# Layer stack, top-8 correlation attention, normalisation and block-quantised projection

A Trainium2 kernel in raw Bass, and a series of changes to it. Each change is traced through the code, then its result is given.

The kernel first runs a layer stack of `DEPTH` = 4 layers on `H` in nine slots, alternating between the two column halves, and then sends 16 row blocks `row(n)` of `X` through a pipeline of steps whose stages lag by up to `LAG` = 4 steps. The tensor engine does the matmuls and transposes, ScalarE the activations and PSUM copies, the Vector engine the elementwise work, GpSimd the `hnc` copies, bias adds and part of the quantisation, and the sync queue the DMAs. The five instruction streams are ordered only by explicit semaphores, and each one that is waited on counts one kind of event (a DMA counts 16), so a wait for a number means that so many counts are complete. `Chain` counts an engine's own instructions where one must wait for an earlier one of the same engine. Quantisation works in the scratch pieces `VB` and `MB`, with block scales in two halves of `qs` and the result in `xq`, which the tensor engine transposes.

## The inputs

The reference program's inputs, by name, type and shape:

~~~text
x: float32 [32, 64, 512]
ctx_4096: float32 [32, 64, 512]
L0_attn_Win: float32 [64, 512]
L0_attn_bin: float32 [64]
L0_attn_ln1_w: float32 [4, 64]
L0_attn_ln1_b: float32 [4, 64]
L0_attn_phz_re: float32 [4, 64]
L0_attn_phz_im: float32 [4, 64]
L0_attn_lc_re: float32 [4, 64]
L0_attn_lc_im: float32 [4, 64]
L0_attn_sc_lin: float32 [4, 64]
L0_attn_ln2_w: float32 [4, 64]
L0_attn_ln2_b: float32 [4, 64]
L0_attn_W1: float32 [4, 256, 64]
L0_attn_b1: float32 [4, 256]
L0_attn_W2: float32 [4, 64, 256]
L0_attn_b2: float32 [4, 64]
L0_attn_lnl_w: float32 [64]
L0_attn_lnl_b: float32 [64]
L0_attn_Wout: float32 [512, 64]
L0_attn_bout: float32 [512]
L0_ffn_weight: float32 [512, 512]
L0_ffn_bias: float32 [512]
~~~

## The kernel

This version passes the check below. Parts that the changes do not touch are left out, as marked.

~~~python
from contextlib import ExitStack
import concourse.bass as bass
import numpy as np
from concourse import mybir
ALU = mybir.AluOpType
ACT = mybir.ActivationFunctionType
AX_X = mybir.AxisListType.X
F32 = mybir.dt.float32
BF16 = mybir.dt.bfloat16
I32 = mybir.dt.int32
P = 128
NB = 32
L = 64
V = 512
D = 64
F = 256
DEPTH = 4
EPS = 1e-5
ROWS = NB * L
PAIRS = ROWS // P
HC = ROWS // 2
SEQ = HC // L
N = 512
VC = V // P
BLK = 32
NBLK = V // BLK
TOP = 8
NG = VC * 2
FIRST = 6
LAG = 4
WROW = PAIRS - VC
TINY = 2.0 ** -100
MAGIC = 1.5 * 2.0 ** 22
SELECTED = -3.0e38
PICKED = -2.9e38
(CY_A, CY_B, CY_N, XQ_B, XW_A, XW_B, XW_N, IC_A, IC_B, OI_A, OI_B, OI_N, IDENT, CENTER, MEAN) = range(15)
NMAT = 15
def correlation_matrices():
    t = np.arange(L, dtype=np.float64)
    def forms(w):
        yr, yi = np.cos(np.outer(w, t)), -np.sin(np.outer(w, t))
        y = np.stack([yr, yr + yi, yi - yr], 1).reshape(-1, L)
        x = np.stack([yr + yi, yr, yi], 1).reshape(-1, L)
        c, s = 2 / L * np.cos(np.outer(w, t)), 2 / L * np.sin(np.outer(w, t))
        corr = np.stack([c - s, s, c], 1).reshape(-1, L)
        back = np.stack([c + s, -s, c], 1).reshape(-1, L)
        return y, x, corr, back
# ... lines 48 to 59 left out
    def into(a, b):
        m = np.zeros((P, P))
        m[:L, :L], m[L:, L:] = a.T, b.T
        return m
    def rest(c, n):
        m = np.zeros((P, P))
        for s in range(2):
            m[s * L:(s + 1) * L, s * 32:(s + 1) * 32] = c.T
            m[s * L:(s + 1) * L, 64 + s * 32:96 + s * 32] = n.T
        return m
# ... lines 70 to 78 left out
NVEC = 12
BIN, LNL_W, LNL_B = (NVEC * DEPTH + k for k in range(3))
NCOLS = NVEC * DEPTH + 3
T_COS, T_SIN, T_COSG, T_SING, T_R, T_INIT = (k * L for k in range(6))
T_VEC = T_INIT + 2
T_LEN = T_VEC + 7
CTX_RING = 4
SLOTS = 2 * DEPTH
class Chain:
    def __init__(self, eng, sem):
        self.eng, self.sem, self.base, self.n, self.start = eng, sem, 0, 0, 0
    def __call__(self, ins):
        ins.then_inc(self.sem, 1)
        self.n += 1
        return self.base + self.n
    def wait(self, mark):
        self.eng.wait_ge(self.sem, mark)
    def then_wait(self, ins):
        self.wait(self(ins))
    def enter(self, turn, per):
        self.start += self.n
        self.base, self.n, self.per = self.start + per * turn, 0, per
    def leave(self, turns):
        assert self.n == self.per, (self.n, self.per)
        self.start += self.per * turns
        self.base, self.n = self.start, 0
def build(nc, xT, x, ctx_in, consts_in, winT, w1T, w2T, woutT, cols, wq_in, rows, out):
    with ExitStack() as stack:
        def sb(name, shape, dt=F32):
            return stack.enter_context(nc.sbuf_tensor(name, shape, dt))
        def sem(name):
            return stack.enter_context(nc.semaphore(name))
        ps = stack.enter_context(nc.psum_tensor("ps", [P, 8 * N], F32))
        def bank(b):
            return ps[:, b * N:(b + 1) * N]
        ctxf = sb("ctxf", [P, PAIRS * 3 * N])
        X = sb("X", [P, PAIRS * N])
        big = sb("big", [P, 16 * N])
        H = sb("H", [P, HC])
        consts = sb("consts", [P, NMAT * P])
        ident_bf = sb("ident_bf", [P, P], BF16)
        ctx_ring = sb("ctx_ring", [P, CTX_RING * N])
        win_sb = sb("win_sb", [P, VC * D])
        w1z = sb("w1z", [P, 2 * F])
        w2_all = sb("w2_all", [P, DEPTH * 2 * D])
# ... lines 124 to 128 left out
        tab = sb("tab", [P, DEPTH * T_LEN])
        cur = sb("cur", [P, T_LEN])
        curm = sb("curm", [P, 7])
        bc = sb("bc", [P, 1 + 8 + VC])
        sm = sb("sm", [P, 24 * DEPTH])
        eps = sb("eps", [P, 1])
        hnc = sb("hnc", [P, 2 * P])
        lnv = sb("lnv", [P, 3 * 2 * 8])
        m8 = sb("m8", [P, 2 * NG * TOP])
        g8 = sb("g8", [P, NG * TOP])
        den = sb("den", [P, 2 * NG])
        qs = sb("qs", [P, 2 * 2 * NBLK])
        qa = sb("qa", [P, NBLK])
# ... lines 142 to 144 left out
        def piece(k, n=1):
            return big[:, k * N:(k + n) * N]
# ... lines 147 to 149 left out
        SQ_LAST, RS_LAST = piece(13), piece(14)
        SQ, RS, XN = ([piece(8 + 2 * k + c) for c in range(2)] for k in range(3))
        VB, MB = piece(14), piece(15)
        HB = [bank(b) for b in (4, 5, 2, 0)]
        HB_LAST = [bank(b) for b in (4, 7, 4, 7)]
        XC = [bank(3), bank(1)]
        PQ = piece(0, 2)
        CR = [piece(2 + k) for k in range(2)]
        CRR, G, WM, WN, WT = (piece(4 + k) for k in range(5))
        PW = [piece(9 + k) for k in range(3)]
        JUNK = piece(12)
        def mat(k):
            return consts[:, k * P:(k + 1) * P]
# ... lines 163 to 168 left out
        s_passed = sem("s_passed")
        (s_zero, s_eps, s_mag, s_tanh, s_winc, s_bc, s_idb, s_winmm, s_h, s_sq1, s_var1, s_rs1, s_xn1, s_silu, s_h2,
         s_xc, s_sq2, s_var2, s_rs2, s_xn2, s_w2c, s_hidmm, s_act, s_mlp, s_cform, s_fe, s_hn) = (
            sem(n) for n in ("s_zero", "s_eps", "s_mag", "s_tanh", "s_winc", "s_bc", "s_idb", "s_winmm", "s_h",
                             "s_sq1", "s_var1", "s_rs1", "s_xn1", "s_silu", "s_h2", "s_xc", "s_sq2", "s_var2",
                             "s_rs2", "s_xn2", "s_w2c", "s_hidmm", "s_act", "s_mlp", "s_cform", "s_fe", "s_hn"))
        s_amax, s_scaled, s_magic, s_rnd, s_qd, s_qt, s_qe = (
            [sem(f"{n}_{k}") for k in "wx"]
            for n in ("s_amax", "s_scaled", "s_magic", "s_rnd", "s_qd", "s_qt", "s_qe"))
        (s_xb, s_xblate, s_hnc, s_y, s_q, s_pq, s_c, s_ce, s_m8, s_d, s_g, s_mr, s_wm, s_rden, s_wn, s_wt, s_wte,
         s_w, s_pw, s_o, s_x2b, s_f, s_store) = (
            sem(n) for n in ("s_xb", "s_xblate", "s_hnc", "s_y", "s_q", "s_pq", "s_c", "s_ce", "s_m8", "s_d",
                             "s_g", "s_mr", "s_wm", "s_rden", "s_wn", "s_wt", "s_wte", "s_w", "s_pw", "s_o",
                             "s_x2b", "s_f", "s_store"))
        s_sum = [sem(f"s_sum{k}") for k in range(3)]
        s_rstd = [sem(f"s_rstd{k}") for k in range(2)]
        s_ln = [sem(f"s_ln{k}") for k in range(3)]
        def pair_rows(t, k, g):
            return t[bass.ts(k + g * (PAIRS // 2), P), :]
        def row(n):
            return X[:, bass.ts(n, N)]
        def slot_loop(eng, slot, chain=None, per=0):
            slot(0, 0, 0, "layer", False)
            slot(1, 0, 1, "layer", True)
            with eng.Fori(1, DEPTH) as l:
                if chain:
                    chain.enter(l - 1, per)
                for s in range(2):
                    slot(2 * l + s, l, s, "layer", True)
            if chain:
                chain.leave(DEPTH - 1)
            slot(SLOTS, DEPTH, 0, "last", True)
        def stage_loop(eng, step, chain=None, per=0):
            for n in range(2, FIRST):
                step(n, n, n % 2, n // 2)
            with eng.Fori(FIRST // 2, PAIRS // 2) as k:
                if chain:
                    chain.enter(k - FIRST // 2, per)
                for g in range(2):
                    step(None, 2 * k + g, g, k)
            if chain:
                chain.leave((PAIRS - FIRST) // 2)
            for n in range(PAIRS, PAIRS + LAG):
                step(n, n, n % 2, n // 2)
        def runs(at, lag):
            return at is None or lag <= at < PAIRS + lag
        def later(at, lag):
            return at is None or lag < at < PAIRS + lag
        assert FIRST > LAG + 1 - 1 and FIRST % 2 == 0 and PAIRS % 2 == 0
        block = stack.enter_context(nc.Block())
        @block.sync
        def _(sp):
            sp.dma_start(raw[:, :], cols).then_inc(s_cols, 16)
            sp.dma_start(win_sb[:, :].rearrange("p (c d) -> p c d", c=VC),
                         winT.rearrange("(c p) d -> p c d", p=P)).then_inc(s_win_in, 16)
            sp.dma_start(consts[:, IDENT * P:], consts_in[:, IDENT * P:]).then_inc(s_mats, 16)
            for cc in range(2):
                for g in range(2):
                    k = 2 * cc + g
                    sp.dma_start(piece(4 * k, 4).rearrange("p (c r) -> p c r", c=VC),
                                 xT.rearrange("(c p) r -> p c r", p=P)[:, :, g * HC + cc * N:g * HC + (cc + 1) * N]
                                 ).then_inc(s_xt[k], 16)
            sp.dma_start(consts[:, 0:IDENT * P], consts_in[:, 0:IDENT * P]).then_inc(s_consts, 16)
            for r in range(2):
                sp.dma_start(ctx_ring[:, r * N:(r + 1) * N], pair_rows(ctx_in, r // 2, r % 2)).then_inc(s_ctx[r], 16)
            sp.dma_start(w2_all[:, :].rearrange("p (l d) -> p l d", d=D),
                         w2T.rearrange("(l p) d -> p l d", p=P)).then_inc(s_w2_in, 16)
            sp.wait_ge(s_zero, 2)
            def layer_weights(l):
                for g in range(2):
                    sp.dma_start(w1z[g * D:(g + 1) * D, g * F:(g + 1) * F],
                                 w1T[bass.ts(l, D), :]).then_inc(s_wl, 16)
            layer_weights(0)
            sp.dma_start(X[:, WROW * N:].rearrange("p (t k) -> p t k", t=VC),
                         wq_in.rearrange("(t p) k -> p t k", p=P)).then_inc(s_wq_in, 16)
            for r in range(2, 4):
                sp.dma_start(ctx_ring[:, r * N:(r + 1) * N], pair_rows(ctx_in, r // 2, r % 2)).then_inc(s_ctx[r], 16)
            for g in range(2):
                sp.dma_start(woz[g * D:(g + 1) * D, g * V:(g + 1) * V], woutT).then_inc(s_wout_in, 16)
            sp.dma_start(rows_sb[:, :], rows.partition_broadcast(P)).then_inc(s_rows, 16)
            def load_x(k0, k1, s):
                for g in range(2):
                    sp.dma_start(X[:, :].rearrange("p (k g c) -> p k g c", g=2, c=V)[:, k0:k1, g, :],
                                 x[g * HC + k0 * P:g * HC + k1 * P, :].rearrange("(k p) c -> p k c", p=P)
                                 ).then_inc(s, 16)
            load_x(0, WROW // 2, s_x)
            with sp.Fori(1, DEPTH) as l:
                for r in range(CTX_RING):
                    sp.wait_ge(s_cform, 3 * (CTX_RING * l + r + 1 - CTX_RING))
                    sp.dma_start(ctx_ring[:, r * N:(r + 1) * N],
                                 pair_rows(ctx_in, 2 * l + r // 2, r % 2)).then_inc(s_ctx[r], 16)
                sp.wait_ge(s_mlp, 2 * l)
                layer_weights(l)
            sp.wait_ge(s_qt[0], VC)
            load_x(WROW // 2, PAIRS // 2, s_xlate)
            with sp.Fori(0, PAIRS // 2) as k:
                for g in range(2):
                    sp.wait_ge(s_ln[2], 2 * k + g + 1)
                    sp.dma_start(pair_rows(out, k, g), row(2 * k + g)).then_inc(s_store, 16)
            sp.wait_ge(s_store, 16 * PAIRS)
        @block.tensor
        def _(pe):
# ... lines 271 to 281 left out
                    for g in range(2):
                        last = mm(ps[g * D:(g + 1) * D, cc * N:(cc + 1) * N], win_sb[:, c * D:(c + 1) * D],
                                  piece(4 * (2 * cc + g) + c), start=(c == 0), stop=(c == VC - 1))
                last.then_inc(s_winmm, 1)
            pe.wait_ge(s_consts, 16)
            pe.wait_ge(s_idb, 1)
            def y_stage(at, n, u):
                if at == 0:
                    pe.wait_ge(s_wout_in, 32)
                    pe.wait_ge(s_rs1, SLOTS + 1)
                pe.wait_ge(s_hnc, n + 1)
                if later(at, 0):
                    pe.wait_ge(s_sum[0], n)
                mm(bank(0), hnc[:, u * P:(u + 1) * P], woz[:, u * V:(u + 1) * V], start=True, stop=True
                   ).then_inc(s_y, 1)
            def q_stage(at, n):
                pe.wait_ge(s_ln[0], n + 1)
                for b, w in enumerate((XW_A, XQ_B)):
                    if runs(at, 2):
                        pe.wait_ge(s_pw, 3 * n - 4 + b)
                    mm(bank(5 + b), mat(w), row(n), start=True, stop=True).then_inc(s_q, 1)
            def corr_stage(at, n):
                pe.wait_ge(s_pq, 2 * n + 2)
                if later(at, 0):
                    pe.wait_ge(s_ce, n)
                for j in range(VC):
                    for b, w in ((0, IC_A), (1, IC_B)):
                        last = mm(ps[:, 2 * N + j * P:2 * N + (j + 1) * P],
                                  PQ[:, b * N + j * P:b * N + (j + 1) * P], mat(w), start=(b == 0), stop=(b == 1))
                last.then_inc(s_c, 1)
            def slot(m, l, s, first, second):
                def context(*tiles):
                    if first == "layer":
                        for t in tiles:
                            r = 2 * s + t // 3
                            if t % 3 == 0:
                                pe.wait_ge(s_ctx[r], 16 * l + 16)
                            if not (isinstance(m, int) and m == 0 and t < 2):
                                pe.wait_ge(s_fe, 6 * m + t - 1)
                            mm(bank(6 + t % 2), mat((CY_A, CY_B, CY_N)[t % 3]), ctx_ring[:, r * N:(r + 1) * N],
                               start=True, stop=True).then_inc(s_cform, 1)
                o = 1 - s
                early = first == "last"
                hb, hs = (HB_LAST, hid_last) if early else (HB, hid)
                if second:
                    pe.wait_ge(s_h2, m)
                    if not (isinstance(m, int) and m < 2):
                        pe.wait_ge(s_h, m)
                    mm(XC[o], mat(CENTER), H[:, o * N:(o + 1) * N], start=True, stop=False,
                       skip_group_check=True).then_inc(s_xc, 1)
                if first:
                    pe.wait_ge(s_sq1, m + 1)
                    mm(bank(0), mat(MEAN), SQ[s], start=True, stop=True).then_inc(s_var1, 1)
                context(0)
                if second:
                    pe.wait_ge(s_sq2, m)
                    mm(bank(2), mat(MEAN), SQ[o], start=True, stop=True).then_inc(s_var2, 1)
                context(1, 2)
                if early:
                    y_stage(0, 0, 0)
                if second and s == 1:
                    pe.wait_ge(s_wl, 32 * l + 32)
                for q in range(4):
                    if second:
                        if q == 0:
                            pe.wait_ge(s_xn2, m)
                        if early and q == 2:
                            q_stage(0, 0)
                        if early and q >= 2:
                            pe.wait_ge(s_act, 4 * m + q - 5)
                        mm(hb[q], w1z[:, q * P:(q + 1) * P], XN[o], start=True, stop=True).then_inc(s_hidmm, 1)
                context(3)
                context(4)
                if early:
                    corr_stage(0, 0)
                    y_stage(1, 1, 1)
                if first == "layer" and s == 1:
                    transposes(0, l + 1, bank(4))
                if second:
                    pe.wait_ge(s_act, 4 * m)
                    pe.wait_ge(s_w2c, l + 1 if s == 1 else l)
                    for j in range(2):
                        for g in range(2):
                            last = mm(XC[o][g * D:(g + 1) * D, :], w2c[:, j * D:(j + 1) * D], hs[2 * g + j],
                                      start=False, stop=(j == 1), skip_group_check=True)
                    last.then_inc(s_mlp, 1)
                context(5)
            def transposes(which, count, to):
                pe.wait_ge(s_qd[which], count)
                dst = to.bitcast(BF16)
                for c in range(VC):
                    last = nc.tensor.transpose(dst[:, c * P:(c + 1) * P], xq[:, c * P:(c + 1) * P], ident_bf[:, :])
                last.then_inc(s_qt[which], 1)
            def step(at, n, u, k):
                if runs(at, 0) and at != 1:
                    y_stage(at, n, u)
                if runs(at, 4):
                    if runs(at, 2):
                        pe.wait_ge(s_wte, n - 1)
                    transposes(1, n - 3, bank(3))
                if runs(at, 2):
                    if at == 2:
                        pe.wait_ge(s_rs1, SLOTS + 2)
                    if later(at, 2):
                        pe.wait_ge(s_sum[1], n - 2)
                    for b, w in enumerate((OI_A, OI_B, OI_N)):
                        pe.wait_ge(s_pw, 3 * n - 5 + b)
                        last = mm(bank(4), mat(w), PW[b], start=(b == 0), stop=(b == 2))
                    last.then_inc(s_o, 1)
                if runs(at, 4):
                    if at == LAG:
                        pe.wait_ge(s_qe[0], VC)
                    pe.wait_ge(s_qe[1], n - 3)
                    if later(at, 4):
                        pe.wait_ge(s_sum[2], n - 4)
                    for c in range(VC):
                        last = mm(bank(1), xqT[:, c * P:(c + 1) * P], wqT[:, c * V:(c + 1) * V],
                                  start=(c == 0), stop=(c == VC - 1))
                    last.then_inc(s_f, 1)
                if runs(at, 0):
                    q_stage(at, n)
                if at == 1:
                    pe.wait_ge(s_sq1, SLOTS + 2)
                    mm(bank(4), mat(MEAN), SQ_LAST, start=True, stop=True).then_inc(s_var1, 1)
                if runs(at, 1):
                    pe.wait_ge(s_wn, n)
                    for j in range(VC):
                        last = nc.tensor.transpose(ps[:, 3 * N + j * P:3 * N + (j + 1) * P],
                                                   WN[:, j * P:(j + 1) * P], mat(IDENT))
                    last.then_inc(s_wt, 1)
                if runs(at, 0):
                    corr_stage(at, n)
                if runs(at, 1):
                    pe.wait_ge(s_wte, n)
                    for b, w, to in ((0, XW_A, 7), (1, XW_B, 5), (2, XW_N, 6)):
                        if b == 0 and later(at, 1):
                            pe.wait_ge(s_pw, 3 * n - 5)
                        mm(bank(to), mat(w), WT, start=True, stop=True).then_inc(s_w, 1)
            slot_loop(pe, slot)
            step(1, 1, 1, 0)
            stage_loop(pe, step)
        @block.scalar
        def _(act):
# ... lines 425 to 432 left out
            chain = Chain(act, s_actc)
            def squares(k, par, m):
                st = lnv[:, (2 * k + par) * 8:(2 * k + par + 1) * 8]
                act.wait_ge(s_sum[k], m + 1)
                chain.then_wait(nc.scalar.mul(st[:, 1:2], st[:, 0:1], -1.0 / V))
                act.sem_inc(s_passed, 1)
                return chain(a(JUNK, row(m), ACT.Square, bias=st[:, 1:2], accum_out=st[:, 2:3]))
            def inverse_root(k, par, mark):
                st = lnv[:, (2 * k + par) * 8:(2 * k + par + 1) * 8]
                chain.wait(mark)
                chain.then_wait(a(st[:, 3:4], st[:, 2:3], ACT.Ln, bias=eps[:, :], scale=1.0 / V))
                return a(st[:, 4:5], st[:, 3:4], ACT.Exp, scale=-0.5)
            def statistics(k, par, m):
                return inverse_root(k, par, squares(k, par, m))
            def corr_out(n, u):
                act.wait_ge(s_c, n + 1)
                a(CR[u], bank(2), ACT.Copy).then_inc(s_ce, 1)
            def slot(m, l, s, first, second):
                o = 1 - s
                early = first == "last"
                hb, hs = (HB_LAST, hid_last) if early else (HB, hid)
                def context(*tiles):
                    if first == "layer":
                        for t in tiles:
                            act.wait_ge(s_cform, 6 * m + t + 1)
                            act.sem_inc(s_passed, 1)
                            a(ctxf[:, bass.ts(6 * m + t, N)], bank(6 + t % 2), ACT.Copy).then_inc(s_fe, 1)
                if first:
                    act.wait_ge(s_h, m + 1)
                    a(SQ[s], H[:, s * N:(s + 1) * N], ACT.Square).then_inc(s_sq1, 1)
                if second:
                    act.wait_ge(s_xc, m)
                    a(SQ[o], XC[o], ACT.Square).then_inc(s_sq2, 1)
                    act.wait_ge(s_cform, 6 * m)
                    act.sem_inc(s_passed, 1)
                    a(ctxf[:, bass.ts(6 * m - 1, N)], bank(7), ACT.Copy).then_inc(s_fe, 1)
                if first:
                    act.wait_ge(s_var1, m + 1)
                    chain.then_wait(a(RS[s], bank(0), ACT.Ln, bias=eps[:, :]))
                    a(RS[s], RS[s], ACT.Exp, scale=-0.5).then_inc(s_rs1, 1)
                context(0)
                if second:
                    act.wait_ge(s_var2, m)
                    chain.then_wait(a(RS[o], bank(2), ACT.Ln, bias=eps[:, :]))
                    a(RS[o], RS[o], ACT.Exp, scale=-0.5).then_inc(s_rs2, 1)
                if early:
                    statistics(0, 0, 0).then_inc(s_rstd[0], 1)
                nc.scalar.preload_act_table_set("silu_and_others")
                if first == "layer":
                    act.wait_ge(s_xn1, m + 1)
                    a(SQ[s], XN[s], ACT.Silu, bias=cur[:, T_VEC + LN1_B:T_VEC + LN1_B + 1],
                      scale=cur[:, T_VEC + LN1_W:T_VEC + LN1_W + 1]).then_inc(s_silu, 1)
                for q in range(4):
                    if second:
                        act.wait_ge(s_hidmm, 4 * m + q - 3)
                        a(hs[q], hb[q], ACT.Silu, bias=curm[:, B1_0 + q % 2:B1_0 + q % 2 + 1]
                          ).then_inc(s_act, 1)
                    if q == 1 or q == 2:
                        context(q)
                if early:
                    corr_out(0, 0)
                nc.scalar.preload_act_table_set("natural_log_exp_and_others")
                context(3)
                if first == "layer" and s == 1:
                    act.wait_ge(s_qt[0], l + 1)
                    act.sem_inc(s_passed, 1)
                    a(wqT[:, :].rearrange("p (c n) -> p c n", c=VC)[:, :, bass.ts(l, P)],
                      bank(4).bitcast(BF16)[:, 0:V].rearrange("p (c n) -> p c n", c=VC), ACT.Copy
                      ).then_inc(s_qe[0], 1)
                context(4)
            nc.scalar.preload_act_table_set("natural_log_exp_and_others")
            slot_loop(act, slot, chain, 4)
            def step(at, n, u, k):
                v = 1 - u
                if runs(at, 4):
                    act.wait_ge(s_qt[1], n - 3)
                    a(xqT, bank(3).bitcast(BF16)[:, 0:V], ACT.Copy).then_inc(s_qe[1], 1)
                if runs(at, 1):
                    act.wait_ge(s_d, 2 * n)
                    a(g8[:, :], g8[:, :], ACT.Exp).then_inc(s_g, 1)
                    a(G, G, ACT.Exp).then_inc(s_g, 1)
                if runs(at, 0):
                    statistics(0, u, n).then_inc(s_rstd[0], 1)
                if at == 1:
                    act.wait_ge(s_h, SLOTS + 2)
                    a(SQ_LAST, H[:, N:2 * N], ACT.Square).then_inc(s_sq1, 1)
                if runs(at, 2):
                    statistics(1, u, n - 2).then_inc(s_rstd[1], 1)
                if runs(at, 1):
                    act.wait_ge(s_wt, n)
                    a(WT, bank(3), ACT.Copy).then_inc(s_wte, 1)
                if at == 1:
                    act.wait_ge(s_var1, SLOTS + 2)
                    chain.then_wait(a(RS_LAST, bank(4), ACT.Ln, bias=eps[:, :]))
                    a(RS_LAST, RS_LAST, ACT.Exp, scale=-0.5).then_inc(s_rs1, 1)
                if runs(at, 4):
                    st = lnv[:, (4 + u) * 8:(5 + u) * 8]
                    mark = squares(2, u, n - 4)
                if runs(at, 0):
                    corr_out(n, u)
                if runs(at, 4):
                    chain.then_wait(inverse_root(2, u, mark))
                    chain.then_wait(a(st[:, 5:6], st[:, 1:2], ACT.Copy, scale=st[:, 4:5]))
                    act.sem_inc(s_passed, 1)
                    a(row(n - 4), row(n - 4), ACT.Identity, bias=st[:, 5:6], scale=st[:, 4:5]).then_inc(s_ln[2], 1)
            step(1, 1, 1, 0)
            stage_loop(act, step, chain, 22)
        @block.gpsimd
        def _(pool):
            g_ = nc.gpsimd
            chain = Chain(pool, s_pool)
            g_.memset(woz[:, :], 0.0).then_inc(s_zero, 1)
            def blocks(ap):
                return ap.rearrange("p (b k) -> p b k", k=BLK)
            def scaled(which, src, par, count):
                pool.wait_ge(s_amax[which], count)
                g_.tensor_tensor(blocks(VB), blocks(src), qs[:, (2 * par + 1) * NBLK:(2 * par + 2) * NBLK]
                                 .unsqueeze(2).broadcast_to([P, NBLK, BLK]), ALU.mult).then_inc(s_scaled[which], 1)
            def rounded(which, count):
                pool.wait_ge(s_magic[which], count)
                chain.then_wait(g_.tensor_tensor(VB, VB, MB, ALU.add))
                g_.tensor_tensor(VB, VB, MB, ALU.subtract).then_inc(s_rnd[which], 1)
            def add_bout(n0, n1, s):
                xs = X[:, n0 * N:n1 * N].rearrange("p (n c) -> p n c", c=V)
                g_.tensor_tensor(xs, xs, rows_sb[:, 0:V].unsqueeze(1).broadcast_to([P, n1 - n0, V]), ALU.add
                                 ).then_inc(s, 1)
            def slot(m, l, s, first, second):
                if first == "layer":
                    if s == 0:
                        if not (isinstance(m, int) and m == 0):
                            pool.wait_ge(s_qd[0], l)
                        scaled(0, X[:, bass.ds(WROW * N + l * N, N)], 0, l + 1)
                    else:
                        rounded(0, l + 1)
            pool.wait_ge(s_wq_in, 16)
            pool.wait_ge(s_winmm, 2)
            slot_loop(pool, slot, chain, 1)
            pool.wait_ge(s_x, 32)
            pool.wait_ge(s_rows, 16)
            for n in range(0, WROW, 4):
                add_bout(n, n + 4, s_xb)
            pool.wait_ge(s_hn, 1)
            for n in range(2):
                g_.tensor_copy(hnc[:, n * P:(n + 1) * P], H[:, 0:P]).then_inc(s_hnc, 1)
            def step(at, n, u, k):
                v = 1 - u
                if at == 3:
                    pool.wait_ge(s_hn, 2)
                if runs(at, 0) and at != 1:
                    if later(at, 1):
                        pool.wait_ge(s_y, n - 1)
                    pool.sem_inc(s_passed, 1)
                    g_.tensor_copy(hnc[:, u * P:(u + 1) * P], H[:, bass.ts(k, P)]).then_inc(s_hnc, 1)
                if runs(at, 4):
                    g_.tensor_tensor(row(n - 4), row(n - 4), rows_sb[:, V:2 * V], ALU.add).then_inc(s_x2b, 1)
                if runs(at, 1):
                    pool.wait_ge(s_m8, n)
                    top = m8[:, v * NG * TOP:(v + 1) * NG * TOP].rearrange("p (g k) -> p g k", k=TOP)
                    g_.tensor_tensor(g8[:, :].rearrange("p (g k) -> p g k", k=TOP), top,
                                     top[:, :, 0:1].broadcast_to([P, NG, TOP]), ALU.subtract).then_inc(s_d, 1)
                    g_.tensor_tensor(G.rearrange("p (g k) -> p g k", k=L), CR[v].rearrange("p (g k) -> p g k", k=L),
                                     top[:, :, 0:1].broadcast_to([P, NG, L]), ALU.subtract).then_inc(s_d, 1)
                if runs(at, 3):
                    if later(at, 3):
                        pool.wait_ge(s_qd[1], n - 3)
                    scaled(1, row(n - 3), v, n - 2)
                if runs(at, 1):
                    if later(at, 1):
                        pool.wait_ge(s_wt, n - 1)
                    pool.wait_ge(s_wm, n)
                    pool.wait_ge(s_rden, n)
                    g_.tensor_tensor(WN.rearrange("p (g k) -> p g k", k=L), WM.rearrange("p (g k) -> p g k", k=L),
                                     den[:, NG:2 * NG].unsqueeze(2).broadcast_to([P, NG, L]), ALU.mult
                                     ).then_inc(s_wn, 1)
                if runs(at, 3):
                    rounded(1, n - 2)
                if at is not None and 1 <= at < 5:
                    pool.wait_ge(s_xlate, 32)
                    add_bout(WROW + at - 1, WROW + at, s_xblate)
            step(1, 1, 1, 0)
            stage_loop(pool, step, chain, 2)
        @block.vector
        def _(dve):
            v_ = nc.vector
            tt, ts, stt = v_.tensor_tensor, v_.tensor_scalar, v_.scalar_tensor_tensor
            v_.memset(w1z[:, :], 0.0).then_inc(s_zero, 1)
            v_.memset(eps[:, :], EPS).then_inc(s_eps, 1)
            ch = Chain(dve, s_dve)
            do = ch.then_wait
            def vec(k):
                return raw[:, k * DEPTH:(k + 1) * DEPTH]
            def s_(k):
                return sm[:, k * DEPTH:(k + 1) * DEPTH]
            TB = tab[:, :].rearrange("p (l t) -> p l t", l=DEPTH)
            def tb(at, n=1):
                return TB[:, :, at:at + n]
            def col(ap):
                return ap.unsqueeze(2)
# ... lines 631 to 634 left out
            do(ts(s_(2), s_(0), 0.0, None, ALU.is_equal))
            tt(s_(3), s_(0), s_(2), ALU.add).then_inc(s_mag, 1)
            dve.wait_ge(s_win_in, 16)
            wv = win_sb[:, :].rearrange("p (c d) -> p c d", c=VC)
            do(v_.tensor_reduce(bc[:, 9:9 + VC], wv, AX_X, ALU.add))
            do(ts(bc[:, 9:9 + VC], bc[:, 9:9 + VC], 1.0 / D, None, ALU.mult))
            tt(wv, wv, bc[:, 9:9 + VC].unsqueeze(2).broadcast_to([P, VC, D]), ALU.subtract).then_inc(s_winc, 1)
            dve.wait_ge(s_tanh, 1)
            do(v_.reciprocal(s_(5), s_(4)))
# ... lines 644 to 691 left out
            for cc in range(2):
                dve.wait_ge(s_winmm, cc + 1)
                ts(H[:, cc * N:(cc + 1) * N], bank(cc), bc[:, 0:1], None, ALU.add).then_inc(s_h, 1)
            dve.wait_ge(s_w2_in, 16)
            w2v = w2_all[:, :].rearrange("p (l d) -> p l d", d=D)
# ... lines 697 to 701 left out
            dve.wait_ge(s_wq_in, 16)
            def blocks(ap):
                return ap.rearrange("p (b k) -> p b k", k=BLK)
            def exponents(dst, src):
                return ts(dst.bitcast(I32), src.bitcast(I32), 0x7F800000, None, ALU.bitwise_and)
            def scales(which, src, par):
                sc = qs[:, 2 * par * NBLK:(2 * par + 1) * NBLK]
                do(v_.tensor_reduce(qa[:, :], blocks(src), AX_X, ALU.max,
                                       apply_absolute_value=True))
                do(exponents(qa[:, :], qa[:, :]))
                do(ts(sc, qa[:, :], TINY, 0.25, ALU.max, ALU.mult))
                v_.reciprocal(qs[:, (2 * par + 1) * NBLK:(2 * par + 2) * NBLK], sc).then_inc(s_amax[which], 1)
            def magic_begin(which, count):
                dve.wait_ge(s_scaled[which], count)
                do(ts(VB, VB, 6.0, -6.0, ALU.min, ALU.max))
                return ch(exponents(MB, VB))
            def magic_end(which, mark):
                ch.wait(mark)
                ts(MB, MB, 1.0, MAGIC, ALU.max, ALU.mult).then_inc(s_magic[which], 1)
            def quantised(which, par, count):
                dve.wait_ge(s_rnd[which], count)
                tt(blocks(xq[:, :]), blocks(VB), qs[:, 2 * par * NBLK:(2 * par + 1) * NBLK].unsqueeze(2)
                   .broadcast_to([P, NBLK, BLK]), ALU.mult).then_inc(s_qd[which], 1)
            def seqs(ap):
                return ap.rearrange("p (s t) -> p s t", t=L)
            def table(at):
                return cur[:, at:at + L].unsqueeze(1).broadcast_to([P, SEQ // 2, L])
            def normalise(k, par, m):
                st = lnv[:, (2 * k + par) * 8:(2 * k + par + 1) * 8]
                dve.wait_ge(s_rstd[k], m + 1)
                ts(row(m), row(m), st[:, 1:2], st[:, 4:5], ALU.add, ALU.mult).then_inc(s_ln[k], 1)
            def residual(k, par, m, b):
                st = lnv[:, (2 * k + par) * 8:(2 * k + par + 1) * 8]
                stt(row(m), bank(b), 0.0, row(m), ALU.add, ALU.add, accum_out=st[:, 0:1]).then_inc(s_sum[k], 1)
            def pair_forms(n, b):
                dve.wait_ge(s_q, 2 * n + b + 1)
                tt(PQ[:, b * N:(b + 1) * N], bank(5 + b), ctxf[:, bass.ds(n * 3 * N + b * N, N)], ALU.mult
                   ).then_inc(s_pq, 1)
            def largest(n, u):
                dve.wait_ge(s_ce, n + 1)
                dve.sem_inc(s_passed, 1)
                top = m8[:, u * NG * TOP:(u + 1) * NG * TOP]
                for g in range(NG):
                    last = v_.max(top[:, g * TOP:(g + 1) * TOP], CR[u][:, g * L:(g + 1) * L])
                last.then_inc(s_m8, 1)
            def last_norm(s, rs):
                h = H[:, s * N:(s + 1) * N]
                dve.wait_ge(s_rs1, SLOTS + s + 1)
                do(tt(h, h, rs, ALU.mult))
                ts(h, h, raw[:, LNL_W:LNL_W + 1], raw[:, LNL_B:LNL_B + 1], ALU.mult, ALU.add).then_inc(s_hn, 1)
            def slot(m, l, s, first, second):
                o = 1 - s
# ... lines 754 to 765 left out
                    dve.sem_inc(s_w2c, 1)
                    magic_end(0, magic_begin(0, l + 1))
                if first == "layer":
                    dve.wait_ge(s_rs1, m + 1)
                    tt(XN[s], h, RS[s], ALU.mult).then_inc(s_xn1, 1)
                if first == "last":
                    last_norm(0, RS[0])
                if second:
                    dve.wait_ge(s_rs2, m)
                    do(tt(XN[o], XC[o], RS[o], ALU.mult))
                    ts(XN[o], XN[o], curm[:, LN2_W:LN2_W + 1], curm[:, LN2_B:LN2_B + 1], ALU.mult, ALU.add
                       ).then_inc(s_xn2, 1)
                if early:
                    dve.wait_ge(s_xb, 1)
                    dve.wait_ge(s_y, 1)
                    residual(0, 0, 0, 0)
                    normalise(0, 0, 0)
                    pair_forms(0, 0)
                    pair_forms(0, 1)
                    largest(0, 0)
                if first == "layer":
                    rf = RS[s]
                    dve.wait_ge(s_xn1, m + 1)
                    ch(v_.tensor_copy(seqs(rf), table(T_R)))
                    if s == 1:
                        quantised(0, 0, l + 1)
                    dve.wait_ge(s_silu, m + 1)
                    v1 = ch(tt(seqs(V1), seqs(SQ[s]), table(T_COS), ALU.mult))
                    v2 = ch(tt(seqs(V2), seqs(SQ[s]), table(T_SIN), ALU.mult))
                    ch.wait(v1)
                    v1 = ch(ts(seqs(V1)[:, :, 0:1], seqs(V1)[:, :, 0:1], cur[:, T_INIT:T_INIT + 1], None, ALU.add))
                    ch.wait(v2)
# ... lines 798 to 804 left out
                    u1 = ch(tt(seqs(U1), seqs(U1), table(T_COSG), ALU.mult))
                    ch.wait(u2)
                    u2 = ch(tt(seqs(U2), seqs(U2), table(T_SING), ALU.mult))
                    ch.wait(u1)
                    do(tt(h, h, U1, ALU.add))
                    tt(h, h, U2, ALU.add).then_inc(s_h2, 1)
                if second and not early:
                    dve.wait_ge(s_mlp, m)
                    ts(ho, XC[o], curm[:, B2:B2 + 1], None, ALU.add).then_inc(s_h, 1)
            slot_loop(dve, slot, ch, 30)
            def step(at, n, u, k):
                v = 1 - u
                def weight_forms(m, b, to):
                    dve.wait_ge(s_w, 3 * m + b + 1)
                    tt(PW[b], bank(to), ctxf[:, bass.ds(m * 3 * N + b * N, N)], ALU.mult).then_inc(s_pw, 1)
                if at is not None and at % 4 == 0 and at < WROW:
                    dve.wait_ge(s_xb, at // 4 + 1)
# ... lines 822 to 827 left out
                if runs(at, 0):
                    dve.wait_ge(s_y, n + 1)
                    residual(0, u, n, 0)
                if runs(at, 1):
# ... lines 832 to 847 left out
                if at == 1:
                    dve.wait_ge(s_mlp, SLOTS)
                    ts(H[:, N:2 * N], XC[1], curm[:, B2:B2 + 1], None, ALU.add).then_inc(s_h, 1)
                if runs(at, 2):
                    dve.wait_ge(s_o, n - 1)
# ... lines 853 to 861 left out
                if runs(at, 4):
                    dve.wait_ge(s_f, n - 3)
                    dve.wait_ge(s_x2b, n - 3)
                    residual(2, u, n - 4, 1)
                if runs(at, 2):
                    normalise(1, u, n - 2)
                if runs(at, 2):
                    dve.wait_ge(s_ln[1], n - 1)
                    dve.sem_inc(s_passed, 1)
                    scales(1, row(n - 2), u)
                if runs(at, 0):
                    largest(n, u)
                if runs(at, 3):
                    quantised(1, v, n - 2)
                if at == 1:
                    last_norm(1, RS_LAST)
                if runs(at, 1):
                    weight_forms(n - 1, 0, 7)
            step(1, 1, 1, 0)
            stage_loop(dve, step, ch, 12)
def kernel(**inputs):
# ... lines 883 to 888 left out
    def by_channel(name):
        a = v["L0_attn_" + name]
        return _np.tile(a.reshape(-1, D).T, (2, 1))
# ... lines 892 to 910 left out
    args = [nc.dram_tensor(k, a.shape, _mybir.dt.from_np(a.dtype), kind="ExternalInput").ap()
            for k, a in arrays.items()]
    out = nc.dram_tensor("out_0_dram", (ROWS, V), F32, kind="ExternalOutput").ap()
# ... lines 914 to 917 left out
~~~

## The check

Each version is built for the chip and then run in the instruction-level simulator with its race detector on. The run must end, and the outputs must be finite and agree with the reference within bounds. A version can fail by a data race (a PSUM bank conflict among them), a semaphore race, a deadlock, NaN or inf, wrong values, a read of memory that it has not written, or a refusal by the build. The simulator fills memory that was never written with NaN and refuses most reads of bytes that still belong to an earlier tile.

## Change 1, to the kernel above

~~~diff
--- before.py
+++ after.py
@@ -769,7 +769,9 @@
                     dve.wait_ge(s_rs1, m + 1)
                     tt(XN[s], h, RS[s], ALU.mult).then_inc(s_xn1, 1)
                 if first == "last":
-                    last_norm(0, RS[0])
+                    dve.wait_ge(s_rs1, m + 1)
+                    do(tt(h, h, RS[s], ALU.mult))
+                    ts(h, h, raw[:, LNL_W:LNL_W + 1], raw[:, LNL_B:LNL_B + 1], ALU.mult, ALU.add).then_inc(s_hn, 1)
                 if second:
                     dve.wait_ge(s_rs2, m)
                     do(tt(XN[o], XC[o], RS[o], ALU.mult))
@@ -782,7 +784,6 @@
                     normalise(0, 0, 0)
                     pair_forms(0, 0)
                     pair_forms(0, 1)
-                    largest(0, 0)
                 if first == "layer":
                     rf = RS[s]
                     dve.wait_ge(s_xn1, m + 1)
@@ -808,10 +809,11 @@
                     ch.wait(u1)
                     do(tt(h, h, U1, ALU.add))
                     tt(h, h, U2, ALU.add).then_inc(s_h2, 1)
-                if second and not early:
+                if second:
                     dve.wait_ge(s_mlp, m)
                     ts(ho, XC[o], curm[:, B2:B2 + 1], None, ALU.add).then_inc(s_h, 1)
             slot_loop(dve, slot, ch, 30)
+            largest(0, 0)
             def step(at, n, u, k):
                 v = 1 - u
                 def weight_forms(m, b, to):
~~~

In the Vector engine's code, the change writes `last_norm(0, RS[0])` out in place, moves `largest(0, 0)` behind `slot_loop`, and lets the last slot also add `B2` to `XC[o]` into `ho`. Two things are to be checked: whether each write of `H[:, N:2 * N]` and its `s_h` count is ordered against ScalarE's read into `SQ_LAST`, and whether the waits on `s_mlp` and `s_ce` form no cycle.

In the last slot `s` is 0 and `o` is 1, so the new add writes the second half of `H` from `XC[1]`. The statement under `at == 1` in `step` still stands and writes `H[:, N:2 * N]` from `XC[1]` again. `s_h` gets 2 from the `s_winmm` loop, 7 from slots 1 to 7, a tenth from the last slot and an eleventh from step 1. ScalarE reads that half into `SQ_LAST` behind `act.wait_ge(s_h, SLOTS + 2)`, which is 10, so the first write releases the read.

The second write's own wait, `dve.wait_ge(s_mlp, SLOTS)`, was met before the first write. The wait on `s_rs1` in `last_norm(1, RS_LAST)` comes later. In the kernel above the Square waits for the `s_h` count that this second write raises, so no earlier wait of the Vector engine can stand for the Square, and nothing orders the second write after the Square's read of `H`. Both writes store the same sum, so a chip would keep the values; the detector's rule is broken.

`s_mlp` 8 needs `s_pq` 2, `s_sum[0]` 1, `s_hnc` 2 and ScalarE's `s_act`, whose Vector inputs are all issued earlier. `s_ce` 1 needs nothing from `largest(0, 0)`. These waits form no cycle.

Verdict: it fails with a data race.

Result: the version failed with a data race.

~~~text
RaceCondition: Single-core race (core 0)
WRITE(H) without proper synchronization with prior op READ(H) which is Activation instruction #157, but this WRITE is only synchronized with Activation instructions through #156.
Prior Instruction I-1207 : ACT Activation wait:S[s_h]>=10 out=[dt.float32@big_set+6656:[[8192, 128], [1, 512]]] in=[dt.float32@H_set+512:[[1024, 128], [1, 512]], 0, 1, 0] func=ActivationFunctionType.Square  update:S[s_sq1]++1
[cut]
~~~

## Change 2, to the kernel above

~~~diff
--- before.py
+++ after.py
@@ -172,9 +172,9 @@
             sem(n) for n in ("s_zero", "s_eps", "s_mag", "s_tanh", "s_winc", "s_bc", "s_idb", "s_winmm", "s_h",
                              "s_sq1", "s_var1", "s_rs1", "s_xn1", "s_silu", "s_h2", "s_xc", "s_sq2", "s_var2",
                              "s_rs2", "s_xn2", "s_w2c", "s_hidmm", "s_act", "s_mlp", "s_cform", "s_fe", "s_hn"))
-        s_amax, s_scaled, s_magic, s_rnd, s_qd, s_qt, s_qe = (
+        s_amax, s_scaled, s_magic, s_qd, s_qt, s_qe = (
             [sem(f"{n}_{k}") for k in "wx"]
-            for n in ("s_amax", "s_scaled", "s_magic", "s_rnd", "s_qd", "s_qt", "s_qe"))
+            for n in ("s_amax", "s_scaled", "s_magic", "s_qd", "s_qt", "s_qe"))
         (s_xb, s_xblate, s_hnc, s_y, s_q, s_pq, s_c, s_ce, s_m8, s_d, s_g, s_mr, s_wm, s_rden, s_wn, s_wt, s_wte,
          s_w, s_pw, s_o, s_x2b, s_f, s_store) = (
             sem(n) for n in ("s_xb", "s_xblate", "s_hnc", "s_y", "s_q", "s_pq", "s_c", "s_ce", "s_m8", "s_d",
@@ -548,10 +548,12 @@
                 pool.wait_ge(s_amax[which], count)
                 g_.tensor_tensor(blocks(VB), blocks(src), qs[:, (2 * par + 1) * NBLK:(2 * par + 2) * NBLK]
                                  .unsqueeze(2).broadcast_to([P, NBLK, BLK]), ALU.mult).then_inc(s_scaled[which], 1)
-            def rounded(which, count):
+            def rounded(which, par, count):
                 pool.wait_ge(s_magic[which], count)
                 chain.then_wait(g_.tensor_tensor(VB, VB, MB, ALU.add))
-                g_.tensor_tensor(VB, VB, MB, ALU.subtract).then_inc(s_rnd[which], 1)
+                chain.then_wait(g_.tensor_tensor(VB, VB, MB, ALU.subtract))
+                g_.tensor_tensor(blocks(xq[:, :]), blocks(VB), qs[:, 2 * par * NBLK:(2 * par + 1) * NBLK].unsqueeze(2)
+                                 .broadcast_to([P, NBLK, BLK]), ALU.mult).then_inc(s_qd[which], 1)
             def add_bout(n0, n1, s):
                 xs = X[:, n0 * N:n1 * N].rearrange("p (n c) -> p n c", c=V)
                 g_.tensor_tensor(xs, xs, rows_sb[:, 0:V].unsqueeze(1).broadcast_to([P, n1 - n0, V]), ALU.add
@@ -563,10 +565,12 @@
                             pool.wait_ge(s_qd[0], l)
                         scaled(0, X[:, bass.ds(WROW * N + l * N, N)], 0, l + 1)
                     else:
-                        rounded(0, l + 1)
+                        if not (isinstance(m, int) and m == 1):
+                            pool.wait_ge(s_qt[0], l)
+                        rounded(0, 0, l + 1)
             pool.wait_ge(s_wq_in, 16)
             pool.wait_ge(s_winmm, 2)
-            slot_loop(pool, slot, chain, 1)
+            slot_loop(pool, slot, chain, 2)
             pool.wait_ge(s_x, 32)
             pool.wait_ge(s_rows, 16)
             for n in range(0, WROW, 4):
@@ -583,8 +587,6 @@
                         pool.wait_ge(s_y, n - 1)
                     pool.sem_inc(s_passed, 1)
                     g_.tensor_copy(hnc[:, u * P:(u + 1) * P], H[:, bass.ts(k, P)]).then_inc(s_hnc, 1)
-                if runs(at, 4):
-                    g_.tensor_tensor(row(n - 4), row(n - 4), rows_sb[:, V:2 * V], ALU.add).then_inc(s_x2b, 1)
                 if runs(at, 1):
                     pool.wait_ge(s_m8, n)
                     top = m8[:, v * NG * TOP:(v + 1) * NG * TOP].rearrange("p (g k) -> p g k", k=TOP)
@@ -596,6 +598,8 @@
                     if later(at, 3):
                         pool.wait_ge(s_qd[1], n - 3)
                     scaled(1, row(n - 3), v, n - 2)
+                if runs(at, 4):
+                    g_.tensor_tensor(row(n - 4), row(n - 4), rows_sb[:, V:2 * V], ALU.add).then_inc(s_x2b, 1)
                 if runs(at, 1):
                     if later(at, 1):
                         pool.wait_ge(s_wt, n - 1)
@@ -605,12 +609,14 @@
                                      den[:, NG:2 * NG].unsqueeze(2).broadcast_to([P, NG, L]), ALU.mult
                                      ).then_inc(s_wn, 1)
                 if runs(at, 3):
-                    rounded(1, n - 2)
+                    if later(at, 3):
+                        pool.wait_ge(s_qt[1], n - 3)
+                    rounded(1, v, n - 2)
                 if at is not None and 1 <= at < 5:
                     pool.wait_ge(s_xlate, 32)
                     add_bout(WROW + at - 1, WROW + at, s_xblate)
             step(1, 1, 1, 0)
-            stage_loop(pool, step, chain, 2)
+            stage_loop(pool, step, chain, 4)
         @block.vector
         def _(dve):
             v_ = nc.vector
@@ -718,10 +724,6 @@
             def magic_end(which, mark):
                 ch.wait(mark)
                 ts(MB, MB, 1.0, MAGIC, ALU.max, ALU.mult).then_inc(s_magic[which], 1)
-            def quantised(which, par, count):
-                dve.wait_ge(s_rnd[which], count)
-                tt(blocks(xq[:, :]), blocks(VB), qs[:, 2 * par * NBLK:(2 * par + 1) * NBLK].unsqueeze(2)
-                   .broadcast_to([P, NBLK, BLK]), ALU.mult).then_inc(s_qd[which], 1)
             def seqs(ap):
                 return ap.rearrange("p (s t) -> p s t", t=L)
             def table(at):
@@ -787,8 +789,6 @@
                     rf = RS[s]
                     dve.wait_ge(s_xn1, m + 1)
                     ch(v_.tensor_copy(seqs(rf), table(T_R)))
-                    if s == 1:
-                        quantised(0, 0, l + 1)
                     dve.wait_ge(s_silu, m + 1)
                     v1 = ch(tt(seqs(V1), seqs(SQ[s]), table(T_COS), ALU.mult))
                     v2 = ch(tt(seqs(V2), seqs(SQ[s]), table(T_SIN), ALU.mult))
@@ -871,8 +871,6 @@
                     scales(1, row(n - 2), u)
                 if runs(at, 0):
                     largest(n, u)
-                if runs(at, 3):
-                    quantised(1, v, n - 2)
                 if at == 1:
                     last_norm(1, RS_LAST)
                 if runs(at, 1):
~~~

The change moves the final multiply into `xq` from the Vector engine's `quantised` into GpSimd's `rounded`, drops `s_rnd`, and places the `s_x2b` add after `scaled`. Two things are to be checked: whether `scales` rewrites a half of `qs` only after `rounded` has read it, and whether `rounded` writes `xq` only after the `transposes` of its previous contents, with no cycle of waits.

Half 0 of `qs` is written by `scales` at step 2, read by `rounded(1, v, n - 2)` at step 3 and rewritten at step 4. At step n the Vector engine passes `dve.wait_ge(s_f, n - 3)` before `scales`. `s_f` n - 3 follows `s_qe[1]`, `s_qt[1]` and `s_qd[1]` at n - 3, so step n - 1's multiply has read its half. In the layers, `transposes(0, l + 1, bank(4))` waits for `s_qd[0]` and precedes the matmul that raises `s_mlp` to 2l + 1, which the Vector engine awaits at the slot's end. Matmuls complete in program order (the Trainium skill, "TensorE: Matmul & The Clock Gate"), so later `scales` calls are covered.

Before writing `xq`, `rounded` waits for `s_qt[0]` l in slot 2l + 1 and `s_qt[1]` n - 3 at steps beyond 3. At step 3, `s_hn` 1 suffices: it follows `s_mlp` 7, hence `transposes(0, 4, ...)`. `s_qt[1]` n - 3 needs `s_qd[1]` n - 3 and `s_wte` n - 1 from step n - 1, and `s_hnc` n + 1 from earlier in GpSimd's step n. The `s_x2b` add now also follows `s_amax[1]` n - 2, raised in step n - 1. No circle forms, and `per` 2 and 4 match two `then_wait` per `rounded`.

Verdict: it passes the check.

Result: the version passed the check.

## Change 3, on top of change 2

~~~diff
--- before.py
+++ after.py
@@ -595,8 +595,6 @@
                     g_.tensor_tensor(G.rearrange("p (g k) -> p g k", k=L), CR[v].rearrange("p (g k) -> p g k", k=L),
                                      top[:, :, 0:1].broadcast_to([P, NG, L]), ALU.subtract).then_inc(s_d, 1)
                 if runs(at, 3):
-                    if later(at, 3):
-                        pool.wait_ge(s_qd[1], n - 3)
                     scaled(1, row(n - 3), v, n - 2)
                 if runs(at, 4):
                     g_.tensor_tensor(row(n - 4), row(n - 4), rows_sb[:, V:2 * V], ALU.add).then_inc(s_x2b, 1)
~~~

The change removes GpSimd's wait on `s_qd[1]` before `scaled(1, ...)` in `step`. Two things are to be checked: whether `scaled` overwrites `VB` only after the previous `rounded` has finished its multiply from `VB` into `xq`, and whether `s_scaled[1]` reaches `magic_begin` only once that `rounded` has finished with `VB` and `MB`.

At step 3 GpSimd runs `rounded(1, 0, 1)`. Its add and subtract are each followed by `chain.then_wait`, but the multiply from `VB` into `xq` only raises `s_qd[1]` to 1. At step 4 `scaled(1, row(1), 1, 2)` writes `VB`. The waits between the two are `s_xlate` 32, `s_y` 3, `s_m8` 4 and `s_amax[1]` 2. They are raised by two DMAs, by PE's step 2 and by the Vector engine's `largest` and `scales` of step 3. The one remaining wait on `s_qd[1]` is in `transposes(1, ...)`, first reached in PE's step 4. No wait therefore covers the multiply, and the write of `VB` races with its read.

`magic_begin` rewrites `VB` and `MB` after `s_scaled[1]`. `MB` is last read by the subtract, which GpSimd awaited before the multiply, so `MB` is ordered. For `VB` the count also covers the multiply, which GpSimd issued before `scaled`'s instruction, so only the write in `scaled` itself is left uncovered against that read.

By the Trainium skill, "GPSIMD Engine Reference", each core finishes its share of one instruction before the next, and both use the same partitions, so a chip would keep the values. The detector's rule is broken.

Verdict: it fails with a data race.

Result: the version failed with a data race.

~~~text
RaceCondition: Single-core race (core 0)
WRITE(big) without proper synchronization with prior op READ(big) which is Pool instruction #44, but this WRITE is only synchronized with Pool instructions through #43.
Prior Instruction I-1720 :  PL TensorTensor wait:S[s_pool]>=10 out=[dt.bfloat16@xq_set:[[512, 128], [1, 512]]] in=[dt.float32@big_set+7168:[[8192, 128], [1, 512]], dt.float32@qs_set:[[64, 128], [1, 16], [0, 32]]] op=AluOpType.mult  update:S[s_qd_x]++1
Current Instruction I-1730 :  PL TensorTensor wait:S[s_amax_x]>=2 out=[dt.float32@big_set+7168:[[8192, 128], [1, 512]]] in=[dt.float32@X_set+512:[[8192, 128], [1, 512]], dt.float32@qs_set+48:[[64, 128], [1, 16], [0, 32]]] op=AluOpType.mult  update:S[s_scaled_x]++1
~~~

## Change 4, on top of change 2

~~~diff
--- before.py
+++ after.py
@@ -561,8 +561,6 @@
             def slot(m, l, s, first, second):
                 if first == "layer":
                     if s == 0:
-                        if not (isinstance(m, int) and m == 0):
-                            pool.wait_ge(s_qd[0], l)
                         scaled(0, X[:, bass.ds(WROW * N + l * N, N)], 0, l + 1)
                     else:
                         if not (isinstance(m, int) and m == 1):
~~~

The change removes GpSimd's wait on `s_qd[0]` before `scaled(0, ...)` in `slot` and keeps the one on `s_qd[1]` in `step`. Two things are to be checked: whether `scaled` overwrites `VB` only after the previous layer's `rounded` has read it into `xq`, and whether `magic_begin` rewrites `MB` only after that `rounded` has subtracted it.

`scaled(0, ..., l + 1)` in slot 2l overwrites `VB`, last read by the multiply of `rounded(0, 0, l)` in slot 2l - 1, which raises `s_qd[0]` to l. The wait that stays is `pool.wait_ge(s_amax[which], count)` with count l + 1, raised by layer l's `scales`. The Vector engine closes slot 2l - 1 with `dve.wait_ge(s_mlp, m)`, m being 2l - 1. In that slot PE issues `transposes(0, l, bank(4))` behind its wait for `s_qd[0]` l, and only then the matmul that raises `s_mlp`. For layer 1 the counts are `s_qd[0]` 1, `s_mlp` 1, `s_amax[0]` 2. Each wait includes the one before, so `scaled` follows the multiply, and slot 0 has no earlier `rounded`.

`magic_begin(0, l + 1)` rewrites `VB` and `MB` after `s_scaled[0]` l + 1, which `scaled` raises on completion. The subtract that reads `MB` was awaited by `chain.then_wait` before the multiply, so both scratch pieces are free.

The first `scaled(1, ...)`, at step 3, follows `s_hn` 1, which the Vector engine raises after `s_mlp` 7 and therefore after `s_qd[0]` 4.

Verdict: it passes the check.

Result: the version passed the check.

## Change 5, on top of change 2

~~~diff
--- before.py
+++ after.py
@@ -114,7 +114,7 @@
         ctxf = sb("ctxf", [P, PAIRS * 3 * N])
         X = sb("X", [P, PAIRS * N])
         big = sb("big", [P, 16 * N])
-        H = sb("H", [P, HC])
+        H = sb("H", [P, HC + P])
         consts = sb("consts", [P, NMAT * P])
         ident_bf = sb("ident_bf", [P, P], BF16)
         ctx_ring = sb("ctx_ring", [P, CTX_RING * N])
@@ -132,7 +132,7 @@
         bc = sb("bc", [P, 1 + 8 + VC])
         sm = sb("sm", [P, 24 * DEPTH])
         eps = sb("eps", [P, 1])
-        hnc = sb("hnc", [P, 2 * P])
+        hnc = sb("hnc", [P, P])
         lnv = sb("lnv", [P, 3 * 2 * 8])
         m8 = sb("m8", [P, 2 * NG * TOP])
         g8 = sb("g8", [P, NG * TOP])
@@ -285,14 +285,14 @@
                 last.then_inc(s_winmm, 1)
             pe.wait_ge(s_consts, 16)
             pe.wait_ge(s_idb, 1)
-            def y_stage(at, n, u):
+            def y_stage(at, n, u, k):
                 if at == 0:
                     pe.wait_ge(s_wout_in, 32)
                     pe.wait_ge(s_rs1, SLOTS + 1)
-                pe.wait_ge(s_hnc, n + 1)
+                pe.wait_ge(s_hnc, k + 1)
                 if later(at, 0):
                     pe.wait_ge(s_sum[0], n)
-                mm(bank(0), hnc[:, u * P:(u + 1) * P], woz[:, u * V:(u + 1) * V], start=True, stop=True
+                mm(bank(0), hnc[:, :], woz[:, u * V:(u + 1) * V], start=True, stop=True
                    ).then_inc(s_y, 1)
             def q_stage(at, n):
                 pe.wait_ge(s_ln[0], n + 1)
@@ -338,7 +338,7 @@
                     mm(bank(2), mat(MEAN), SQ[o], start=True, stop=True).then_inc(s_var2, 1)
                 context(1, 2)
                 if early:
-                    y_stage(0, 0, 0)
+                    y_stage(0, 0, 0, 0)
                 if second and s == 1:
                     pe.wait_ge(s_wl, 32 * l + 32)
                 for q in range(4):
@@ -354,7 +354,7 @@
                 context(4)
                 if early:
                     corr_stage(0, 0)
-                    y_stage(1, 1, 1)
+                    y_stage(1, 1, 1, 0)
                 if first == "layer" and s == 1:
                     transposes(0, l + 1, bank(4))
                 if second:
@@ -374,7 +374,7 @@
                 last.then_inc(s_qt[which], 1)
             def step(at, n, u, k):
                 if runs(at, 0) and at != 1:
-                    y_stage(at, n, u)
+                    y_stage(at, n, u, k)
                 if runs(at, 4):
                     if runs(at, 2):
                         pe.wait_ge(s_wte, n - 1)
@@ -542,6 +542,7 @@
             g_ = nc.gpsimd
             chain = Chain(pool, s_pool)
             g_.memset(woz[:, :], 0.0).then_inc(s_zero, 1)
+            g_.memset(H[:, HC:], 0.0)
             def blocks(ap):
                 return ap.rearrange("p (b k) -> p b k", k=BLK)
             def scaled(which, src, par, count):
@@ -576,17 +577,11 @@
             for n in range(0, WROW, 4):
                 add_bout(n, n + 4, s_xb)
             pool.wait_ge(s_hn, 1)
-            for n in range(2):
-                g_.tensor_copy(hnc[:, n * P:(n + 1) * P], H[:, 0:P]).then_inc(s_hnc, 1)
+            g_.tensor_copy(hnc[:, :], H[:, 0:P]).then_inc(s_hnc, 1)
             def step(at, n, u, k):
                 v = 1 - u
                 if at == 3:
                     pool.wait_ge(s_hn, 2)
-                if runs(at, 0) and at != 1:
-                    if later(at, 1):
-                        pool.wait_ge(s_y, n - 1)
-                    pool.sem_inc(s_passed, 1)
-                    g_.tensor_copy(hnc[:, u * P:(u + 1) * P], H[:, bass.ts(k, P)]).then_inc(s_hnc, 1)
                 if runs(at, 1):
                     pool.wait_ge(s_m8, n)
                     top = m8[:, v * NG * TOP:(v + 1) * NG * TOP].rearrange("p (g k) -> p g k", k=TOP)
@@ -608,6 +603,10 @@
                     g_.tensor_tensor(WN.rearrange("p (g k) -> p g k", k=L), WM.rearrange("p (g k) -> p g k", k=L),
                                      den[:, NG:2 * NG].unsqueeze(2).broadcast_to([P, NG, L]), ALU.mult
                                      ).then_inc(s_wn, 1)
+                if u == 1 and runs(at, 0):
+                    pool.wait_ge(s_y, n + 1)
+                    pool.sem_inc(s_passed, 1)
+                    g_.tensor_copy(hnc[:, :], H[:, bass.ts(k + 1, P)]).then_inc(s_hnc, 1)
                 if runs(at, 3):
                     if later(at, 3):
                         pool.wait_ge(s_qt[1], n - 3)
~~~

The change halves `hnc` to one buffer, fills it once per two steps after `WN` is written, and pads `H` by `P` zeroed columns for the last copy. Two things are to be checked: whether the `s_hnc` and `s_y` counts order each copy against both `y_stage` reads without a deadlock, and whether the final copy's read of `H[:, HC:]` is ordered after its `memset`, which increments no semaphore.

The copy before the steps raises `s_hnc` to 1, and `y_stage` for n = 0 and 1 waits for `k + 1` = 1. At odd step n = 2k + 1 GpSimd waits for `s_y` n + 1 = 2k + 2, so both matmuls that read block k are complete. It then copies block k + 1 and raises `s_hnc` to k + 2, which the `y_stage` of steps 2k + 2 and 2k + 3 awaits. The y of step n opens PE's step n (y 1 lies in the last slot), and PE needs GpSimd's `s_wn` n in that same step before it can reach step n + 1. The copy after `WN` therefore waits for nothing that lies behind it. The second half of `H` is first read for k + 1 = 4, at step 7, after `s_hn` 2 at step 3.

At step 15, k is 7, and `bass.ts(8, P)` is columns 1024 to 1151, exactly `H[:, HC:]`. The `memset` is GpSimd's second instruction. Many later GpSimd instructions are awaited on `s_pool` before step 15, and by the Trainium skill, "GPSIMD Engine Reference", a core finishes its share of each instruction before the next. Those waits cover the `memset`. No `y_stage` awaits `s_hnc` 9, so the zeros are never used.

Verdict: it passes the check.

Result: the version passed the check.
